# A change to a kernel

A Trainium2 kernel in raw Bass. Each change is traced through the code before it is run; then its result is given, and at the end why.

## The inputs

The reference program's inputs, by name, type and shape:

~~~text
L0_attn_x: float32 [16, 256, 128]
L0_attn_Wq: float32 [4096, 128]
L0_attn_bq: float32 [4096]
L0_attn_Wk: float32 [512, 128]
L0_attn_bk: float32 [512]
L0_attn_Wv: float32 [512, 128]
L0_attn_bv: float32 [512]
L0_attn_Wo: float32 [128, 4096]
L0_attn_bo: float32 [128]
L0_attn_sinks: float32 [64]
L0_ffn_gate_kernel: float32 [128, 16]
L0_ffn_gate_bias: float32 [16]
L0_ffn_w_gate: float32 [16, 128, 64]
L0_ffn_w_up: float32 [16, 128, 64]
L0_ffn_w_down: float32 [16, 64, 128]
L0_ffn_sw_gate: float32 [128, 128]
L0_ffn_sw_up: float32 [128, 128]
L0_ffn_sw_down: float32 [128, 128]
L0_c: float32 [16, 128]
L0_wmod: float32 [128, 768]
L1_attn_wq_lat: float32 [128, 32]
L1_attn_wk_lat: float32 [128, 32]
L1_attn_wv_lat: float32 [128, 32]
L1_attn_wq_heads: float32 [32, 128]
L1_attn_wk_heads: float32 [32, 128]
L1_attn_wv_heads: float32 [32, 128]
L1_attn_w_proj: float32 [128, 128]
L1_attn_b_proj: float32 [128]
L1_ffn_phi_w: float32 [2048, 128]
L1_ffn_phi_b: float32 [2048]
L1_ffn_expert_w: float32 [64, 128, 128]
L1_ffn_expert_b: float32 [64, 128]
L1_c: float32 [16, 128]
L1_wmod: float32 [128, 768]
L2_attn_miu_x: float32 [1, 1, 128]
L2_attn_lambda_: float32 [5, 1, 1, 128]
L2_attn_A_lora: float32 [128, 160]
L2_attn_B_lora: float32 [5, 32, 128]
L2_attn_td_miu: float32 [1, 1, 128]
L2_attn_td_A: float32 [128, 64]
L2_attn_td_B: float32 [64, 128]
L2_attn_u: float32 [2, 64]
L2_attn_Wr: float32 [128, 128]
L2_attn_Wk: float32 [128, 128]
L2_attn_Wv: float32 [128, 128]
L2_attn_Wg: float32 [128, 128]
L2_attn_Wo: float32 [128, 128]
L2_attn_gn_gamma: float32 [128]
L2_attn_gn_beta: float32 [128]
L2_ffn_Wg: float32 [16, 128]
L2_ffn_W1: float32 [16, 128, 128]
L2_ffn_b1: float32 [16, 128]
L2_ffn_W2: float32 [16, 128, 128]
L2_ffn_b2: float32 [16, 128]
L2_ffn_W3: float32 [16, 128, 128]
L2_ffn_b3: float32 [16, 128]
L2_c: float32 [16, 128]
L2_wmod: float32 [128, 768]
L3_attn_Wq: float32 [128, 128]
L3_attn_bq: float32 [128]
L3_attn_Wk: float32 [128, 128]
L3_attn_bk: float32 [128]
L3_attn_Wv: float32 [128, 128]
L3_attn_bv: float32 [128]
L3_attn_Wo: float32 [128, 128]
L3_attn_bo: float32 [128]
L3_ffn_Wg: float32 [8, 128]
L3_ffn_W1: float32 [8, 256, 128]
L3_ffn_W2: float32 [8, 128, 256]
L3_ffn_W3: float32 [8, 256, 128]
L3_c: float32 [16, 128]
L3_wmod: float32 [128, 768]
~~~

## The kernel

This version passes the check below. Parts that the changes do not touch are left out, as marked.

~~~python
from contextlib import ExitStack
import numpy as np
import concourse.bass as bass
from concourse import mybir
F32 = mybir.dt.float32
I32 = mybir.dt.int32
U32 = mybir.dt.uint32
BF16 = mybir.dt.bfloat16
F32R = mybir.dt.float32r
ALU = mybir.AluOpType
ACT = mybir.ActivationFunctionType
AX = mybir.AxisListType.X
P = 128
NB = 16
NT = 32
PHASES = (0, 7)
NEG = -1e30
TW = 11036
# ... lines 19 to 23 left out
L0F = [("gk", 16), ("gb", 16), ("w1", 1024), ("w3", 1024), ("w2", 2048), ("sw1", 128),
# ... lines 25 to 27 left out
SM = [("wlat", 96), ("wq96", 512), ("wk96", 512), ("wv96", 128), ("wproj", 512), ("bproj", 1),
# ... lines 29 to 37 left out
def width(spec):
    return sum(w for _, w in spec)
class Chain:
    def __init__(self, sem):
        self.sem, self.n = sem, 0
    def then(self, inst):
        inst.then_inc(self.sem, 1)
        self.n += 1
        return self.n
# ... lines 47 to 51 left out
        self.sem, self.base = sem, base
    def __call__(self, v):
        return self.sem, self.base + v
def past(e, sig, v):
    if v > 0:
        e.wait_ge(sig.sem, sig.base + v)
def done(inst, sig, when=True):
    if when:
        inst.then_inc(sig.sem, 1)
class Region:
    def __init__(self, ap, width_):
        self.ap, self.w, self.at = ap, width_, 0
    def get(self, n):
        a = self.at
        self.at += n
        assert self.at <= self.w, (self.at, self.w)
        return self.ap[:, a:a + n]
    def many(self, n, w):
        return [self.get(w) for _ in range(n)]
def views(tile, spec, at=0):
# ... lines 72 to 78 left out
def sems(k, kind, **totals):
    out = {}
    for n, total in totals.items():
        key = f"{kind}_{n}"
        if key not in k.counted:
            k.counted[key] = [k.ctx.enter_context(k.nc.semaphore(key)), 0]
        sem, base = k.counted[key]
        out[n] = Sig(sem, base)
        k.counted[key][1] = base + total
    return out
def setup(nc, ctx, dram, out):
# ... lines 90 to 92 left out
    sem = lambda n: ctx.enter_context(nc.semaphore(n))
    one = lambda n: Sig(sem(n), 0)
    k.cd, k.cp, k.ca, k.cq = (Chain(sem(f"s_{n}")) for n in ("dve", "pe", "act", "pool"))
# ... lines 96 to 100 left out
    k.X = sb("X", 4096)
    k.HT = sb("HT", 4096)
    k.W1 = sb("W1", width(L1F))
    k.W2 = sb("W2", width(L2F))
    k.W3 = sb("W3", width(SM))
    k.C_tile = sb("C", width(CONST))
    k.C = views(k.C_tile, CONST)
    k.modT = sb("modT", 4 * 96)
    k.gbbc = sb("gbbc", 2048)
    k.MV = sb("MV", 64)
    k.rs = sb("rs", 64)
    k.T = sb("T", TW)
    k.QK = ctx.enter_context(nc.sbuf_tensor("QK", [P, 5120], F32R))
    k.st6 = sb("st6", 24)
    k.s_aggr, k.s_h, k.s_turned, k.s_xn = one("s_aggr"), one("s_h"), one("s_turned"), one("s_xn")
# ... lines 116 to 119 left out
    k.bank = [ctx.enter_context(nc.psum_tensor(f"ps{i}", [P, 512], F32)) for i in range(8)]
# ... lines 121 to 124 left out
def transpose(k, e, out, in_):
    return e.transpose(out, in_, k.C["ident"])
def stats(k, e, i):
    n = k.n_stats
    k.n_stats += 1
    st = k.st6[:, 6 * (n % 4):6 * (n % 4) + 6]
    past(e, k.s_aggr, n - 3)
    k.cd.then(e.bn_stats(st, k.X[:, i * 128:(i + 1) * 128]))
    k.cd.hold(e)
    e.bn_aggr(k.MV[:, 2 * i:2 * i + 2], st).then_inc(k.s_aggr.sem, 1)
# ... lines 135 to 138 left out
    r.at = width(MODS)
# ... lines 140 to 175 left out
    c.then(e.scalar_tensor_tensor(out=b, in0=g, scalar=-1.0, in1=g, op0=ALU.mult, op1=ALU.max))
# ... lines 177 to 185 left out
    region.at = n
    g.col = k.modT[:, 96 * l + 80:96 * l + 96]
    return g
def gate_rows_dve(k, g, e, *ends):
# ... lines 190 to 192 left out
    for h in range(4):
        past(e, k.s_row, 4 * g.no + h - 1)
        e.tensor_tensor(g.scr[h % 2].rearrange("p (b d) -> p b d", b=4),
                        k.C["ident"].unsqueeze(1).broadcast_to([P, 4, 128]),
                        g.col[:, 4 * h:4 * h + 4].unsqueeze(2).broadcast_to([P, 4, 128]),
                        ALU.mult).then_inc(k.s_diag.sem, 1)
def gate_rows_pe(k, g, e):
    for h in range(4):
        e.wait_ge(*k.s_diag(4 * g.no + h + 1))
        past(e, k.s_rows, 4 * g.no + h - 1)
        e.matmul(k.bank[7 - h % 2][:, :], k.C["ones"], g.scr[h % 2], start=True, stop=True).then_inc(k.s_row.sem, 1)
def gate_rows_act(k, g, e):
    for h in range(4):
        e.wait_ge(*k.s_row(4 * g.no + h + 1))
        e.activation(k.gbbc[:, 512 * h:512 * h + 512], k.bank[7 - h % 2][:, :], ACT.Copy).then_inc(k.s_rows.sem, 1)
def layernorm_plan(k, l, sub, no, region):
    n = K()
    n.no, n.s_c = no, 96 * l + 48 * sub
    n.var = k.MV[:, :].rearrange("p (t c) -> p t c", c=2)[:, :, 1]
    n.mean = k.MV[:, :].rearrange("p (t c) -> p t c", c=2)[:, :, 0]
    n.rstd, n.v1 = k.rs[:, 0:32], k.rs[:, 32:64]
    n0 = region.at
    n.xn = region.many(8, 128)
    region.at = n0
    return n
def layernorm_dve(k, n, e, *ends):
    e.wait_ge(*k.s_aggr(32 * (n.no + 1)))
    for s, v in ends:
        e.wait_ge(s, v)
    e.tensor_scalar(n.v1, n.var, 1e-5, None, ALU.add).then_inc(k.s_var.sem, 1)
    e.wait_ge(*k.s_std(n.no + 1))
    k.cd.then(e.reciprocal(n.rstd, n.v1))
    k.cd.hold(e)
    for i in range(NT):
        if i > 7:
            e.wait_ge(*k.s_turned(32 * n.no + i - 7))
        e.tensor_scalar(n.xn[i % 8], k.X[:, i * 128:(i + 1) * 128], n.mean[:, i:i + 1], n.rstd[:, i:i + 1],
                        ALU.subtract, ALU.mult).then_inc(k.s_xn.sem, 1)
def layernorm_pe(k, n, e):
    for i in range(NT):
        c, j = divmod(i, 4)
        e.wait_ge(*k.s_xn(32 * n.no + i + 1))
        if c > 3:
            e.wait_ge(*k.s_h(16 * n.no + 2 * (c - 3)))
        transpose(k, e, k.bank[c % 4][:, 128 * j:128 * j + 128], n.xn[i % 8]).then_inc(k.s_turned.sem, 1)
def layernorm_act(k, n, e):
    e.wait_ge(*k.s_var(n.no + 1))
    e.activation(n.v1, n.v1, ACT.Sqrt, bias=0.0, scale=1.0).then_inc(k.s_std.sem, 1)
    for b in range(NB):
        c = b // 2
        e.wait_ge(*k.s_turned(32 * n.no + 4 * c + 4))
        e.activation(k.HT[:, b * 256:(b + 1) * 256], k.bank[c % 4][:, (b % 2) * 256:(b % 2) * 256 + 256], ACT.Identity,
                     scale=k.modT[:, n.s_c + 16 + b:n.s_c + 17 + b],
                     bias=k.modT[:, n.s_c + b:n.s_c + b + 1]).then_inc(k.s_h.sem, 1)
def attention_plan(k, l, no, w, t_w):
    a = K()
# ... lines 249 to 507 stand in the diff
    e.wait_ge(*a.t_w)
# ... lines 509 to 519 stand in the diff
    a.l, a.no, a.causal, a.w, a.t_w = l, no, causal, w, t_w
    a.scale = 8 ** -0.5
    a.slots = 4 * NB
    a.w1 = 128 if causal else 256
    a.qT, a.kT = ([k.QK[:, 512 * i + 2560 * j:512 * i + 2560 * j + 512] for i in range(5)] for j in range(2))
    R, G = Region(k.T, TW), Region(k.gbbc, 2048)
    a.PT = R.many(2, 2048)
    a.oT, a.va = R.many(2, 1024), R.many(2, 1024)
    a.whole, a.mb, a.junk = R.many(2, 512), R.many(2, 256), [k.W2[:, 384 * i:384 * i + 384] for i in range(2)]
    a.mx, a.rin = R.many(2, 32), R.many(2, 16)
    a.pick, a.hb = R.get(256).bitcast(BF16), R.get(16).bitcast(BF16)
    a.wo, a.msel, a.rows = R.get(128), R.get(4), [R.many(2, 32) for _ in range(2)]
    a.bga = R.get(16)
    a.mT = [R.get(128).bitcast(BF16) for _ in range(2)]
    a.oN, a.oc, a.yT, a.lats = G.many(2, 256), G.many(2, 256), G.many(2, 256), G.many(2, 256)
    a.far, a.near, a.side = k.bank[0:4], k.bank[4:6], k.bank[6:8]
    a.uses = {}
    for step in heads_steps(a):
        if step[0] not in ("far", "near0", "near1", "mb", "warm"):
            a.uses[step] = len(a.uses)
    n = len(a.uses)
    a.s = sems(k, "h", side=n, free0=(n + 1) // 2, free1=n // 2, far=4 * a.slots, near=4 * a.slots, max=4 * a.slots,
               exp=4 * a.slots, kept=a.slots, high=0 if causal else 4 * NB, low=4 * NB, mb=NB, ready=5)
    return a
def heads_steps(a):
    misc = {0: (("q0", 8), ("k0", 8)), 1: (("out", -9), ("nat0", -5), ("nat1", -5)),
            2: (("mt", 2), ("q1", 6), ("k1", 6)), 3: (("x", -11), ("v", 1), ("back", -7), ("lat", 9))}
    yield "wo", 0
    for s in range(-9, a.slots + 8):
        if 0 <= s < a.slots:
            yield "far", s
        if s == -3:
            yield "warm", 0
        if s % 4 == 2 and 0 <= s + 2 < a.slots:
            yield "mb", (s + 2) // 4
        if 0 <= s + 6 < a.slots:
            yield "near0", s + 6
        if 0 <= s - 1 < a.slots:
            yield "pv", s - 1
        if 0 <= s + 6 < a.slots:
            yield "near1", s + 6
        for step, ahead in misc[s % 4]:
            n = (s + ahead) // 4
            if 0 <= n < NB and (step != "lat" or a.causal):
# ... lines 564 to 566 left out
def heads_part(a, n):
    return a.qT[n // 2 % 5], a.kT[n // 2 % 5]
def heads_room(a, e, step, n):
    u = a.uses[step, n]
    past(e, a.s["free1" if u % 2 else "free0"], u // 2)
    return a.side[u % 2]
def heads_filled(a, e, step, n):
    u = a.uses[step, n]
    e.wait_ge(*a.s["side"](u + 1))
# ... lines 576 to 579 left out
def heads_pe(k, a, e):
    s, w = a.s, a.w
    e.wait_ge(*a.t_w)
    for step, n in heads_steps(a):
# ... lines 584 to 588 left out
        elif step == "far":
# ... lines 590 to 594 left out
            for kt in range(2):
                q0 = 256 - a.w1 if kt else 0
# ... lines 597 to 606 left out
        elif step in ("near0", "near1"):
# ... lines 608 to 619 left out
        elif step == "pv":
            b, c = divmod(n, 4)
            o, pt, v = heads_room(a, e, step, n), a.PT[n % 2], a.va[b % 2]
# ... lines 623 to 627 left out
            for kt in range(2):
                q0 = 256 - a.w1 if kt else 0
# ... lines 630 to 634 left out
        elif step in ("lat", "q0", "q1", "k0", "k1", "v"):
# ... lines 636 to 639 left out
            else:
                e.wait_ge(*k.s_h(16 * a.no + n + 1))
            o = heads_room(a, e, step, n)
            if step == "lat":
                e.matmul(o[0:96, 0:256], w["wlat"], x, start=True, stop=True).then_inc(s["side"].sem, 1)
            elif step == "v":
                wv = w["wv96"][0:96, :] if a.causal else w["v3"]
# ... lines 647 to 661 left out
        elif step in ("nat0", "nat1"):
            qt = int(step[3])
# ... lines 664 to 668 left out
        elif step == "back":
            o = heads_room(a, e, step, n)
            for qt in range(2):
                e.wait_ge(*heads_taken(a, f"nat{qt}", n))
# ... lines 673 to 682 left out
        elif step == "out":
# ... lines 684 to 686 left out
            e.matmul(o[:, 0:256], a.wo, a.oc[n % 2], start=True, stop=True).then_inc(s["side"].sem, 1)
# ... lines 688 to 693 left out
def heads_dve(k, a, e):
    s, w, c_ = a.s, a.w, k.cd
    filled = lambda step, n: s["side"](a.uses[step, n] + 1)
    e.wait_ge(*k.s_h(16 * a.no + 16))
# ... lines 698 to 703 left out
    turned = k.C["ident"].rearrange("p (g c d) -> p c g d", g=2, c=2)
# ... lines 705 to 714 left out
    for step, n in heads_steps(a):
        if step in ("near0", "near1"):
            b, c = divmod(n, 4)
            mx = a.mx[b % 2].rearrange("p (q g c) -> p q g c", q=2, g=4)
            for p in range(2):
                g = 2 * int(step[4]) + p
                e.wait_ge(*s["near"](4 * n + g + 1))
                if a.causal:
# ... lines 723 to 725 left out
                    e.tensor_tensor_reduce(a.junk[p][:, 128:384], a.near[p][:, 128:384], k.C["mcaus"], 1.0, -3.0e38, ALU.add,
                                           ALU.max, mx[:, 1, g, c:c + 1]).then_inc(s["max"].sem, 1)
# ... lines 728 to 730 left out
        elif step in PARTS and not a.causal:
            j, m = int(step[1]), 4 * n + PARTS.index(step)
            past(e, s["low"], m - 1)
            o, free = heads_filled(a, e, step, n)
            bias = w[f"b{step[0]}3"][:, 2 * j:2 * j + 2].unsqueeze(2).broadcast_to([P, 2, 256])
            e.tensor_tensor(a.whole[m % 2].rearrange("p (c t) -> p c t", c=2), o[:, :].rearrange("p (c t) -> p c t", c=2),
                            bias, ALU.add).then_inc(free.sem, 1)
        elif step == "mb":
# ... lines 739 to 741 left out
            if n >= 2:
                e.wait_ge(*filled("mt", n - 2))
# ... lines 744 to 748 left out
        elif step == "pv":
            b, c = divmod(n, 4)
            if b >= 2:
                e.wait_ge(*filled("nat1", b - 2))
            o, free = heads_filled(a, e, step, n)
            e.tensor_copy(a.oT[b % 2][:, 256 * c:256 * c + 256], o[:, 0:256]).then_inc(free.sem, 1)
        elif step == "v":
            v4 = a.va[n % 2].rearrange("p (t h w) -> p t h w", t=2, h=16)
            if n >= 2:
                e.wait_ge(*filled("pv", 4 * n - 5))
            o, free = heads_filled(a, e, step, n)
            p4 = o[:, 0:256].rearrange("p (t h w) -> p t h w", t=2, h=16)
            for j in range(2):
                if a.causal:
                    done(e.tensor_copy(v4[:, j, :, 0:8], p4[:, j]), free, j == 1)
                else:
                    bv = w["bv3"].rearrange("p (h w) -> p h w", h=16)
                    done(e.tensor_tensor(v4[:, j, :, 0:8], p4[:, j], bv, ALU.add), free, j == 1)
        elif step in ("nat0", "nat1"):
            qt = int(step[3])
            o3 = a.oN[n % 2][:, 128 * qt:128 * qt + 128].rearrange("p (h w) -> p h w", w=8)
            if n >= 2:
                e.wait_ge(*filled("back", n - 2))
            o, free = heads_filled(a, e, step, n)
# ... lines 773 to 775 left out
            e.tensor_tensor(o3, n3[:, :, 0:8], a.rin[qt].unsqueeze(2).broadcast_to([P, 16, 8]),
                            ALU.mult).then_inc(free.sem, 1)
        elif step == "wo":
            o, free = heads_filled(a, e, step, n)
            e.tensor_copy(a.wo, o[:, 0:128]).then_inc(free.sem, 1)
        elif step == "x":
            x = k.X[:, n * 256:n * 256 + 256]
            o, free = heads_filled(a, e, step, n)
            e.tensor_tensor(x, x, o[:, 0:256], ALU.add).then_inc(free.sem, 1)
# ... lines 785 to 787 left out
def heads_act(k, a, e):
    s, w = a.s, a.w
    filled = lambda step, n: s["side"](a.uses[step, n] + 1)
    e.wait_ge(*k.s_h(16 * a.no + 16))
    e.wait_ge(*a.t_w)
    for step, n in heads_steps(a):
        if step == "far":
            if n >= 2:
                e.wait_ge(*filled("pv", n - 2))
            for g in range(4):
                e.wait_ge(*s["far"](4 * n + g + 1))
                e.activation(a.PT[n % 2][:, 512 * g:512 * g + 256 + a.w1], a.far[g][:, 0:256 + a.w1], ACT.Exp, bias=0.0,
                             scale=a.scale).then_inc(s["exp"].sem, 1)
        elif step == "lat":
            if n >= 2:
                e.wait_ge(*filled("v", n - 2))
            o, free = heads_filled(a, e, step, n)
            e.activation(a.lats[n % 2][0:96, :], o[0:96, 0:256], ACT.Copy, bias=0.0, scale=1.0).then_inc(free.sem, 1)
        elif step in PARTS:
# ... lines 807 to 809 left out
            sign, mask = k.C["split"][:, at:at + 1], k.C["split"][:, at + 1:at + 2]
            past(e, s["far"], 8 * (2 * n + j - 4))
            if a.causal:
                past(e, s["low"], m - 1)
                o, free = heads_filled(a, e, step, n)
                e.activation(a.whole[m % 2], o[:, :], ACT.Copy, bias=0.0, scale=mask)
                e.activation(dst, o[:, :], ACT.Copy, bias=0.0, scale=sign).then_inc(free.sem, 1)
            else:
                e.wait_ge(*heads_taken(a, step, n))
                e.activation(dst, a.whole[m % 2], ACT.Copy, bias=0.0, scale=sign)
                e.activation(a.whole[m % 2], a.whole[m % 2], ACT.Copy, bias=0.0, scale=mask).then_inc(s["high"].sem, 1)
        elif step == "mt":
            past(e, s["far"], 16 * (n - 1))
            o, free = heads_filled(a, e, step, n)
            e.activation(a.mT[n % 2], o[:, 0:256], ACT.Copy, bias=0.0, scale=1.0).then_inc(free.sem, 1)
        elif step == "out":
            if n >= 2:
                e.wait_ge(*filled("x", n - 2))
            if n == 0:
                e.wait_ge(*s["ready"](5))
            o, free = heads_filled(a, e, step, n)
            e.activation(a.yT[n % 2], o[:, 0:256], ACT.Identity, bias=a.bga[:, n:n + 1],
                         scale=k.modT[:, 96 * a.l + 32 + n:96 * a.l + 33 + n]).then_inc(free.sem, 1)
        elif step == "back":
            if n >= 2:
                e.wait_ge(*filled("out", n - 2))
            o, free = heads_filled(a, e, step, n)
            e.activation(a.oc[n % 2], o[:, 0:256], ACT.Copy, bias=0.0, scale=1.0).then_inc(free.sem, 1)
def heads_pool(k, a, e):
    s = a.s
    e.wait_ge(*k.s_h(16 * a.no + 16))
    e.wait_ge(*a.t_w)
    for i in range(2):
        k.cq.then(e.memset(a.va[i], 0.0))
        k.cq.hold(e)
        e.memset(a.va[i].rearrange("p (h w) -> p h w", w=32)[:, :, 8:9], 1.0).then_inc(s["ready"].sem, 1)
        e.memset(a.mb[i], 0.0).then_inc(s["ready"].sem, 1)
    for step, n in heads_steps(a):
        if step in PARTS:
# ... lines 849 to 883 left out
    r.at = n0
def gate_groups_act(k, f, e):
    e.wait_ge(*f.s["logits"](1))
    e.activation(f.g[0], k.bank[4][:, 0:512], ACT.Exp, bias=0.0, scale=-1.0).then_inc(f.s["gexp"].sem, 1)
def gate_groups_dve(k, f, q):
    c, l, w = k.cd, f.l, f.w
    s, m, g, gr, rk, wt, den, C = f.g
# ... lines 891 to 940 left out
    q.tensor_tensor(f.comb[:, :, 0:16], w3_, bc(den, 16), ALU.mult).then_inc(f.s["comb"].sem, 1)
def moe_plan(k, l, no, gate, t_w, r):
# ... lines 943 to 947 left out
    f.sg, f.h, f.acc, f.ym = r.many(3, 512), r.many(3, 512), r.many(2, 512), r.many(2, 512)
# ... lines 949 to 958 left out
    f.s = sems(k, "f", **totals)
# ... lines 960 to 963 left out
    for sem, v in f.ends:
# ... lines 965 to 1010 left out
def moe_act(k, f, e):
    s, w, l, E = f.s, f.w, f.l, f.E
    gate_groups_act(k, f, e)
    for sem, v in f.ends:
        e.wait_ge(sem, v)
    e.wait_ge(*s["comb"](1))
    for u in range(8 * E):
# ... lines 1018 to 1020 left out
        e.activation(f.sg[u % 3], k.bank[2 * (u % 2)][:, :], ACT.Silu,
                     bias=(w["b1"][:, x_e:x_e + 1] if l == 2 else 0.0), scale=1.0).then_inc(s["silu"].sem, 1)
def moe_dve(k, f, e):
    s, w, l, E, c_ = f.s, f.w, f.l, f.E, k.cd
    for sem, v in f.ends:
# ... lines 1026 to 1032 left out
    at = [None] * 4
    for u in range(8 * E + 1):
# ... lines 1035 to 1045 left out
        if u >= 1:
            d = u - 1
            B, x_e = divmod(d, E)
            A = f.acc[B % 2]
# ... lines 1050 to 1057 left out
            for q in range(2 if two else 1):
                for j in range(4):
# ... lines 1060 to 1065 left out
                    if two:
                        src = ys[j // 2][:, 256 * (j % 2) + 128 * q:256 * (j % 2) + 128 * q + 128]
# ... lines 1068 to 1114 left out
    f.sg, f.kk, f.t, f.cd, f.pr, f.thr, f.mx, f.need, f.c8, f.top = r.many(10, 8)
    f.two, f.run, f.dst, f.pre = r.many(4, 512)
# ... lines 1117 to 1123 left out
    f.sums, f.idx, f.wt = r.get(160), r.get(32), r.get(32)
    f.sil = r.many(3, 512)
    free = Region(k.W1[:, width(L3F):width(L1F)], width(L1F) - width(L3F))
# ... lines 1127 to 1156 left out
    for sem, v in f.ends:
# ... lines 1158 to 1181 left out
        one = f.is_lo[i % 8].rearrange("p (n e) -> p n e", e=8)
# ... lines 1183 to 1214 left out
    for sem, v in f.ends:
# ... lines 1216 to 1219 left out
                     scale=1.0).then_inc(s["taken"].sem, 1)
# ... lines 1221 to 1229 left out
    e.activation(f.E0, f.E0, ACT.Exp, bias=0.0, scale=1.0).then_inc(s["gexp"].sem, 1)
# ... lines 1231 to 1235 left out
        e.activation(f.xT[x % 2], k.bank[6 + x % 2][:, :], ACT.Copy, bias=0.0, scale=1.0).then_inc(s["taken"].sem, 1)
# ... lines 1237 to 1242 left out
    c_, s, banks = k.cd, f.s, (k.bank[5], k.bank[6])
    S, Y, A, E0 = f.S, f.Y, f.A, f.E0
    sg, kk, t, cd, pr, thr, mx, need, c8 = f.sg, f.kk, f.t, f.cd, f.pr, f.thr, f.mx, f.need, f.c8
    e_t = lambda ap: ap.rearrange("p (t e) -> p e t", e=8)
    over = lambda ap: ap.unsqueeze(1).broadcast_to([P, NT, 8])
    for sem, v in f.ends:
# ... lines 1249 to 1292 left out
    half = lambda ap: ap.rearrange("p (x c) -> p x c", x=2)
# ... lines 1294 to 1296 left out
    z, src, dst = 1, f.run, f.dst
# ... lines 1298 to 1302 left out
        src, dst = dst, src
# ... lines 1304 to 1308 left out
    first, among = f.pre[:, 0:256], f.pre[:, 256:512]
# ... lines 1310 to 1319 left out
    c_.then(q.scalar_tensor_tensor(out=Y, in0=Y, scalar=1.0, in1=B, op0=ALU.add, op1=ALU.mult))
# ... lines 1321 to 1331 left out
    at = lambda ap: ap.rearrange("p (t h e) -> p t h e", h=4, e=8)
# ... lines 1333 to 1348 left out
                        ALU.is_equal).then_inc(s["one"].sem, 1)
# ... lines 1350 to 1387 left out
    src = f.E0
# ... lines 1389 to 1431 left out
    f.bias, f.eighths = k.QK[0:16, 0:2048], k.QK[0:16, 2048:2176]
    r.at = n1
# ... lines 1434 to 1437 left out
    r.at = n1
    f.ET = [r.get(8192), f.w["ew"]]
    rw.at = 0
# ... lines 1441 to 1451 left out
    for sem, v in f.t_w:
        e.wait_ge(sem, v)
def soft_pe(k, f, e):
    s, w, bank = f.s1, f.w, k.bank
# ... lines 1456 to 1499 left out
    turn = bank[7]
# ... lines 1501 to 1542 left out
    s, w, bank, c_ = f.s1, f.w, k.bank, k.cd
    turn = bank[7]
# ... lines 1545 to 1564 left out
            e.reciprocal(f.small[4 + d % 2], f.small[2 + d % 2]).then_inc(s["inv"].sem, 1)
# ... lines 1566 to 1584 left out
    e.tensor_scalar(f.sd, mv2[:, :, 1], 1e-5, None, ALU.add).then_inc(s["stats"].sem, 1)
# ... lines 1586 to 1607 left out
            e.tensor_tensor(f.dl[n % 2], bank[n % 3][:, :], f.mb[B % 2], ALU.subtract).then_inc(s["shift"].sem, 1)
# ... lines 1609 to 1612 left out
            e.reciprocal(f.rc[b % 2][:, h], bank[3 + b % 2][:, h]).then_inc(s["inv"].sem, 1)
# ... lines 1614 to 1628 left out
    s, w, bank = f.s1, f.w, k.bank
# ... lines 1630 to 1641 left out
                e.activation(f.L[i % 2][:, 512 * j:512 * j + 512], bank[j][:, :], ACT.Copy).then_inc(s["taken"].sem, 1)
        if i >= 1:
            e.wait_ge(*s["shift"](i))
            e.activation(f.E[(i - 1) % 4], f.E[(i - 1) % 4], ACT.Exp).then_inc(s["exps"].sem, 1)
# ... lines 1646 to 1689 left out
                            bc(f.small[i % 2], 32), ALU.subtract).then_inc(s["shift"].sem, 1)
# ... lines 1691 to 1735 left out
    for sem, v in f.t_w:
        e.wait_ge(sem, v)
def filled(f, B, i):
    return f.s["proj"], 13 * B + i + 1
def taken(f, B, i):
    if i < MIX:
        return f.s["ra"], 7 * B + i + 1
    if i < TDA:
        return f.s["rd"], 6 * B + i - MIX + 1
    if i < GP:
        return f.s["ra"], 7 * B + i - TDA + 3
    return f.s["rd"], 6 * B + 6
# ... lines 1748 to 1759 left out
        for _ in f:
            pass
        for _ in p:
# ... lines 1763 to 1767 left out
        bk = k.bank[4 + u % 3]
# ... lines 1769 to 1861 left out
    bank = lambda i: k.bank[4 + (13 * B + i) % 3]
# ... lines 1863 to 1881 left out
    e.activation(d, d, ACT.Exp, scale=-1.0).then_inc(s["decay"].sem, 1)
# ... lines 1883 to 1928 left out
    w, s, c_ = f.w, f.s, k.cd
    x, dx = k.HT[:, 512 * B:512 * B + 512], f.dxa[B % 2]
    bank = lambda i: k.bank[4 + (13 * B + i) % 3]
# ... lines 1932 to 1953 left out
    s, c_ = f.s, k.cd
# ... lines 1955 to 1971 left out
        R, Kx = f.Rr[i % 2], f.Kr[i % 2]
# ... lines 1973 to 2013 left out
    s, w, c_ = f.s2, f.w, k.cd
# ... lines 2015 to 2056 left out
    e.memset(f.Pq, 1.0).then_inc(f.s["one"].sem, 1)
    e.memset(f.Qq, 1.0).then_inc(f.s["one"].sem, 1)
# ... lines 2059 to 2063 left out
        e.memset(t, 0.0).then_inc(f.s["zero"].sem, 1)
# ... lines 2065 to 2070 left out
        sm = views(k.W3, SM)
# ... lines 2072 to 2228 left out
    at = 0
# ... lines 2230 to 2250 left out
def _layouts(i):
    A = {n: np.asarray(v) for n, v in i.items()}
# ... lines 2253 to 2260 left out
    wk = A["L0_attn_Wk"].reshape(8, 64, 128)
    bk = A["L0_attn_bk"].reshape(8, 64)
# ... lines 2263 to 2285 left out
    col = lambda n: A[n].reshape(-1)
# ... lines 2287 to 2324 left out
~~~

## The check

Each version is built for the chip and then run in the instruction-level simulator with its race detector on. The run must end, and the outputs must be finite and agree with the reference within bounds. A version can fail by a data race, a semaphore race, a deadlock, NaN or inf, wrong values, a read of memory that it has not written, or a refusal by the build. The simulator fills memory that was never written with NaN and refuses most reads of bytes that still belong to an earlier tile. The race detector takes semaphore waits and drains, with what follows from them, as order. Queue order serves between TensorE's matmuls and transposes, except in the row-tile case below; on another engine it does not order a compute instruction's write after an earlier compute instruction's read, whatever the distance. It also counts as data races, when nothing orders them, two engines on one PSUM bank and 32-partition quadrant, reads included; two matmuls from different row tiles of one tiling mode into one bank and quadrant; and two Pool instructions in which different Q7 cores both read or both write the same 16 partitions, the cores being counted from each operand's start partition. A wait on an engine's compute instruction covers its earlier compute instructions. Most reads of SBUF or PSUM bytes last written under another tensor's name are refused, padding included.

## Change 1, to the kernel above

~~~diff
--- before.py
+++ after.py
@@ -249,259 +249,257 @@
     a.l, a.w, a.t_w, a.no = l, w, t_w, no
     a.nG, a.HG, a.d, a.CH = 8, 8, 64, 4
     a.scale = a.d ** -0.5
-    a.per = 2 * a.HG // 4
-    a.groups, a.units = NB * a.nG, NB * a.nG * a.per
-    R, G = Region(k.T, TW), Region(k.gbbc, 2048)
+    a.groups, a.units = NB * a.nG, 2 * NB * a.nG
+    R, G, W = Region(k.T, TW), Region(k.gbbc, 2048), Region(k.W3, width(SM))
     a.qT, a.kT = R.many(2, 1024), R.many(2, 256)
     a.nv = 3
     a.va = G.many(a.nv, 128)
-    a.Pr = R.many(3, 1024) + [G.get(1024)]
-    a.Sm = R.many(3, 1024)
-    a.PT = [k.W3[:, 1024 * i:1024 * i + 1024] for i in range(2)]
-    a.mxs, a.ngs, a.ess, a.dens, a.rins, a.tks = (R.many(4, 4) for _ in range(6))
+    a.Sm = R.many(2, 1536)
+    a.Pr = R.many(2, 1536) + [W.get(1536), k.W2[:, width(L0F):width(L0F) + 1536]]
+    a.PT = W.many(2, 1536)
+    a.mxs, a.ngs, a.ess, a.dens, a.rins, a.tks = (R.many(4, 8) for _ in range(6))
     a.oT = R.many(2, a.CH * 256)
     a.yT = G.get(256)
     a.nsink = R.get(64)
     b_ = k.bank
     a.Sb, a.Tb, a.Ob, a.side, a.acc = b_[0:3], b_[3:5], b_[5], b_[6], b_[7]
-    a.uses = {}
-    for step in attention_steps(a):
-        if step[0] in ("q0", "q1", "kv"):
-            a.uses[step] = len(a.uses)
-    u, tiles = a.units, attention_turns(a, a.units)
-    a.s = sems(k, "a", zero=a.nv, half=2 * u, masked=2 * u, shift=u, sshift=u, exps=u, sexp=u, inv=u, norm=u, turn=tiles,
-               even=(tiles + 1) // 2, odd=tiles // 2, values=u, o=u, side=len(a.uses), free=len(a.uses), out=a.groups,
-               y=NB, yread=NB, x=NB)
+    a.uses = {("q0", 0): 0, ("kv", 0): 1, ("q1", 0): 2}
+    for n in range(1, a.groups):
+        for part in ("q0", "kv", "q1"):
+            a.uses[part, n] = len(a.uses)
+    u = a.units
+    a.s = sems(k, "a", zero=a.nv, half=3 * u, masked=3 * u, shift=u, sshift=u, exps=u, sexp=u, inv=u, norm=2 * u, turn=3 * u,
+               even=2 * u, odd=u, values=u, o=u, side=len(a.uses), free=len(a.uses), out=a.groups, y=NB, yread=NB, x=NB)
     return a
-def attention_steps(a):
-    per, late = a.per, 5
-    before, after = {}, {}
-    for n in range(a.groups):
-        for p, part in enumerate(("q0", "q1", "kv")):
-            before.setdefault(max(0, n * per - 4 + p), []).append((part, n))
-        at = n * per + per - 1 + late
-        after.setdefault(at, []).append(("out", n))
-        if n % a.nG == a.nG - 1:
-            after.setdefault(at + 1, []).append(("x", n))
-    for i in range(a.units + late + 5):
-        first = [("scores", i)] if i < a.units else []
-        if 1 <= i < a.units + 1:
-            first.append(("weigh", i - 1))
-        if 3 <= i < a.units + 3:
-            first.append(("turn", i - 3))
-        yield from before.get(i, []) + first if i == 0 else first + before.get(i, [])
-        if i < a.units:
-            yield ("exps", i)
-        if 4 <= i < a.units + 4:
-            yield ("values", i - 4)
-        yield from after.get(i, [])
-def attention_place(a, i):
-    n, r = divmod(i, a.per)
-    qt, s4 = divmod(r, a.HG // 4)
-    return n, qt, s4, 1 + qt
-def attention_turns(a, i):
-    if i <= 0:
-        return 0
-    n, r = divmod(i, a.per)
-    return n * (a.per + a.per // 2) + r + max(0, r - a.per // 2)
+TURN_LAG = 3
+def attention_rounds(a):
+    for i in range(a.units + 6):
+        at = lambda lag: i - lag if 0 <= i - lag < a.units else None
+        n, odd = divmod(i, 2)
+        ahead = n + 1 if n + 1 < a.groups else None
+        done_ = n - 3 if 0 <= n - 3 < a.groups else None
+        yield i, at, odd, ahead, done_
 def attention_pe(k, a, e):
-    s, w, per = a.s, a.w, a.per
+    s, w = a.s, a.w
     h0 = 16 * a.no
-    turns = lambda i: attention_turns(a, i)
     taken = lambda step, n: a.uses[step, n] + 1
     e.wait_ge(*k.s_h(h0 + 16))
     e.wait_ge(*a.t_w)
-    for step, n in attention_steps(a):
-        if step in ("q0", "q1", "kv"):
-            b, g = divmod(n, a.nG)
-            x = k.HT[:, b * 256:(b + 1) * 256]
-            past(e, s["free"], a.uses[step, n])
-            e.wait_ge(*k.s_h(h0 + b + 1))
-            if step == "kv":
-                e.matmul(a.side[:, 0:256], w["wk"][:, 128 * g:128 * g + 128], x, start=True, stop=True)
-                for j in range(2):
-                    done(e.matmul(a.side[:, 256 + 64 * j:320 + 64 * j], x[:, 128 * j:128 * j + 128],
-                                  w["wv"][:, 64 * g:64 * g + 64], start=True, stop=True), s["side"], j == 1)
+    def project(step, n):
+        b, g = divmod(n, a.nG)
+        x = k.HT[:, b * 256:(b + 1) * 256]
+        past(e, s["free"], a.uses[step, n])
+        if step == "kv":
+            e.matmul(a.side[:, 0:256], w["wk"][:, 128 * g:128 * g + 128], x, start=True, stop=True)
+            for j in range(2):
+                done(e.matmul(a.side[:, 256 + 64 * j:320 + 64 * j], x[:, 128 * j:128 * j + 128],
+                              w["wv"][:, 64 * g:64 * g + 64], start=True, stop=True), s["side"], j == 1)
+        else:
+            j = int(step[1])
+            for c in range(2):
+                done(e.matmul(a.side[:, 256 * c:256 * c + 256],
+                              w["wq"][:, 512 * g + 128 * (2 * j + c):512 * g + 128 * (2 * j + c) + 128], x,
+                              start=True, stop=True), s["side"], c == 1)
+    def scores(i):
+        n, s4 = divmod(i, 2)
+        q, kt = a.qT[n % 2], a.kT[n % 2]
+        e.wait_ge(*s["free"](max(taken(f"q{s4}", n), taken("kv", n))))
+        past(e, s["masked"], 3 * i)
+        for p, qt, j, last in ((0, 0, 0, 0), (1, 1, 0, 0), (0, 0, 1, 0), (0, 1, 0, 0), (1, 1, 1, 1), (0, 1, 1, 1),
+                               (1, 0, 0, 0), (1, 0, 1, 1)):
+            r, c, w_ = slice(64 * p, 64 * p + 64), 2 * s4 + j, 256 if qt else 128
+            o = a.Sb[p][:, 256 * j:256 * j + 256] if qt else a.Sb[2][:, 256 * p + 128 * j:256 * p + 128 * j + 128]
+            done(e.matmul(o, q[r, 256 * c + 128 * qt:256 * c + 128 * qt + 128], kt[r, 0:w_], start=True, stop=True),
+                 s["half"], last)
+    def turn(i):
+        pr = a.Pr[i % 4]
+        for c in range(3):
+            t = 3 * i + c
+            if c == 0:
+                e.wait_ge(*s["norm"](2 * i + 1))
+                past(e, s["odd"], i)
+            elif c == 1:
+                past(e, s["even"], 2 * i)
             else:
-                j = int(step[1])
-                for c in range(2):
-                    done(e.matmul(a.side[:, 256 * c:256 * c + 256],
-                                  w["wq"][:, 512 * g + 128 * (2 * j + c):512 * g + 128 * (2 * j + c) + 128], x,
-                                  start=True, stop=True), s["side"], c == 1)
-        elif step == "scores":
-            i = n
-            n, qt, s4, nk = attention_place(a, i)
-            q, kt, w_ = a.qT[n % 2], a.kT[n % 2], 128 * nk
-            e.wait_ge(*s["free"](max(taken(f"q{s4}", n), taken("kv", n))))
-            for j in range(2):
-                for p in range(2):
-                    half = 2 * i + p
-                    c, r = 2 * s4 + j, slice(64 * p, 64 * p + 64)
-                    if j == 0:
-                        past(e, s["masked"], half - 2)
-                    done(e.matmul(a.Sb[half % 3][:, w_ * j:w_ * j + w_], q[r, 256 * c + 128 * qt:256 * c + 128 * qt + 128],
-                                  kt[r, 0:w_], start=True, stop=True), s["half"], j == 1)
-        elif step == "turn":
-            i = n
-            n, qt, s4, nk = attention_place(a, i)
-            for c in range(nk):
-                t = turns(i) + c
-                bk = a.Tb[t % 2]
-                e.wait_ge(*s["norm"](i + 1))
-                past(e, s["odd"] if t % 2 else s["even"], t // 2)
-                for h in range(4):
-                    done(transpose(k, e, bk[:, 128 * h:128 * h + 128],
-                                   a.Pr[i % 4][:, 256 * h + 128 * c:256 * h + 128 * c + 128]), s["turn"], h == 3)
-        elif step == "values":
-            i = n
-            n, qt, s4, nk = attention_place(a, i)
-            v, pt = a.va[n % a.nv], a.PT[i % 2]
-            e.wait_ge(*s["free"](taken("kv", n)))
-            past(e, s["o"], i)
-            for c in range(nk):
-                t = turns(i) + c
-                e.wait_ge(*s["odd" if t % 2 else "even"](t // 2 + 1))
-                x = pt[:, 512 * c:512 * c + 512].rearrange("p (a r q) -> p r a q", a=2, r=2)
-                for r in range(2):
-                    done(e.matmul(a.Ob[64 * r:64 * r + 64, 0:256], v[:, 64 * c:64 * c + 64], x[:, r],
-                                  start=(c == 0), stop=(c == nk - 1)), s["values"], c == nk - 1 and r == 1)
-        elif step == "out":
+                e.wait_ge(*s["norm"](2 * i + 2))
+                past(e, s["even"], 2 * i + 1)
+            for h in range(4):
+                x = pr[:, 256 * h + 128 * c:256 * h + 128 * c + 128] if c < 2 else pr[:, 1024 + 128 * h:1152 + 128 * h]
+                done(transpose(k, e, a.Tb[t % 2][:, 128 * h:128 * h + 128], x), s["turn"], h == 3)
+    def values(i):
+        v, pt = a.va[i // 2 % a.nv], a.PT[i % 2]
+        past(e, s["o"], i)
+        for c in range(3):
+            e.wait_ge(*(s["odd"](i + 1) if c == 1 else s["even"](2 * i + (2 if c else 1))))
+            x = pt[:, 512 * c:512 * c + 512].rearrange("p (a r q) -> p r a q", a=2, r=2)
+            at, tile = (256, c) if c < 2 else (0, 0)
+            for r in range(2):
+                done(e.matmul(a.Ob[64 * r:64 * r + 64, at:at + 256], v[:, 64 * tile:64 * tile + 64], x[:, r],
+                              start=(c != 1), stop=(c != 0)), s["values"], c == 2 and r == 1)
+    for step in ("q0", "kv", "q1"):
+        project(step, 0)
+    for i, at, odd, ahead, n in attention_rounds(a):
+        if at(0) is not None:
+            scores(i)
+        if odd and ahead is not None:
+            project("kv", ahead)
+        if not odd and n is not None:
             b, g = divmod(n, a.nG)
             past(e, s["x"], b)
-            e.wait_ge(*s["o"]((n + 1) * per))
+            e.wait_ge(*s["o"](2 * n + 2))
             for c in range(a.CH):
                 done(e.matmul(a.acc[:, 0:256], w["wo"][:, (g * a.CH + c) * 128:(g * a.CH + c + 1) * 128],
                               a.oT[n % 2][:, 256 * c:256 * c + 256], start=(g == 0 and c == 0),
                               stop=(g == a.nG - 1 and c == a.CH - 1)), s["out"], c == a.CH - 1)
-        elif step == "x":
+        if at(TURN_LAG) is not None:
+            turn(at(TURN_LAG))
+        if ahead is not None:
+            project("q1" if odd else "q0", ahead)
+        if odd and n is not None and n % a.nG == a.nG - 1:
             e.wait_ge(*s["y"](n // a.nG + 1))
             for j in range(2):
                 done(transpose(k, e, a.acc[:, 128 * j:128 * j + 128], a.yT[:, 128 * j:128 * j + 128]), s["yread"], j == 1)
+        if at(TURN_LAG) is not None:
+            values(at(TURN_LAG))
 def attention_dve(k, a, e):
-    s, w, per, c_ = a.s, a.w, a.per, k.cd
-    turns = lambda i: attention_turns(a, i)
-    filled = lambda step, n: a.uses[step, n] + 1
+    s, w, c_ = a.s, a.w, k.cd
     e.wait_ge(*k.s_h(16 * a.no + 16))
     e.wait_ge(*a.t_w)
     c_.then(e.tensor_scalar(a.nsink, w["sink"], -1.0, None, ALU.mult))
     c_.hold(e)
     e.wait_ge(*s["zero"](a.nv))
-    for step, n in attention_steps(a):
-        if step == "scores":
-            i = n
-            n, qt, s4, nk = attention_place(a, i)
-            w_, g = 128 * nk, n % a.nG
-            mx, ng, tk = a.mxs[i % 4], a.ngs[i % 4], a.tks[i % 4]
+    def project(step, n):
+        g = n % a.nG
+        e.wait_ge(*s["side"](a.uses[step, n] + 1))
+        past(e, s["half"], 6 * (n - 1))
+        if step == "q1":
+            for c in range(2):
+                done(e.tensor_scalar(a.qT[n % 2][:, 512 + 256 * c:768 + 256 * c], a.side[:, 256 * c:256 * c + 256],
+                                     w["bq"][:, 4 * g + 2 + c:4 * g + 3 + c], None, ALU.add), s["free"], c == 1)
+        else:
+            e.tensor_scalar(a.kT[n % 2], a.side[:, 0:256], w["bk"][:, g:g + 1], None, ALU.add)
+            past(e, s["values"], 2 * (n + 1 - a.nv))
+            bv = w["bv"][:, 64 * g:64 * g + 64].unsqueeze(1).broadcast_to([P, 2, 64])
+            e.tensor_tensor(a.va[n % a.nv].rearrange("p (t w) -> p t w", t=2),
+                            a.side[:, 256:384].rearrange("p (t w) -> p t w", t=2), bv, ALU.add).then_inc(s["free"].sem, 1)
+    def mask(i, bank):
+        sm, mx = a.Sm[i % 2], a.mxs[i % 4]
+        e.wait_ge(*s["half"](3 * i + (1 if bank == 1 else 3)))
+        for x in range(4 if bank == 2 else 2):
+            h = x if bank == 2 else 2 * bank + x
+            if bank == 2:
+                o, src, m, col = sm[:, 1024 + 128 * h:1152 + 128 * h], a.Sb[2][:, 128 * x:128 * x + 128], \
+                    k.C["mwin"][:, 128:256], h
+            else:
+                o, src, m, col = sm[:, 256 * h:256 * h + 256], a.Sb[bank][:, 256 * x:256 * x + 256], k.C["mwin"], 4 + h
+            done(e.tensor_tensor_reduce(o, src, m, 1.0, -3.0e38, ALU.add, ALU.max, mx[:, col:col + 1]), s["masked"],
+                 x == (3 if bank == 2 else 1))
+    both = lambda ap: ap.rearrange("p (t h) -> p t h", t=2)
+    for step in ("kv", "q1"):
+        project(step, 0)
+    for i, at, odd, ahead, n in attention_rounds(a):
+        v = at(TURN_LAG + 1)
+        if v is not None:
+            m, s4 = divmod(v, 2)
+            e.wait_ge(*s["values"](v + 1))
+            past(e, s["out"], m - 1)
+            e.tensor_copy(a.oT[m % 2].rearrange("p (s a t q) -> p s t a q", s=2, a=2, t=2)[:, s4],
+                          a.Ob[:, :].rearrange("p (t a q) -> p t a q", t=2, a=2)).then_inc(s["o"].sem, 1)
+        if at(0) is not None:
+            past(e, s["exps"], i - 1)
             past(e, s["shift"], i - 3)
-            mask = k.C["mwin"] if nk == 2 else k.C["mwin"][:, 128:256]
-            sm = a.Sm[i % 3]
-            past(e, s["exps"], i - 2)
-            for p in range(2):
-                bk = a.Sb[(2 * i + p) % 3]
-                e.wait_ge(*s["half"](2 * i + p + 1))
-                for j in range(2):
-                    h = 2 * p + j
-                    done(e.tensor_tensor_reduce(sm[:, 256 * h:256 * h + w_], bk[:, j * w_:j * w_ + w_], mask, 1.0,
-                                                -3.0e38, ALU.add, ALU.max, mx[:, h:h + 1]), s["masked"], j == 1)
-            e.wait_ge(*s["masked"](2 * i + 2))
+            mask(i, 1)
+        if odd and ahead is not None:
+            project("kv", ahead)
+        t = at(TURN_LAG)
+        if t is not None:
+            e.wait_ge(*s["turn"](3 * t + 2))
+            past(e, s["values"], t - 1)
+            e.tensor_copy(a.PT[t % 2][:, 512:1024], a.Tb[(3 * t + 1) % 2][:, :]).then_inc(s["odd"].sem, 1)
+        if at(0) is not None:
+            mask(i, 0)
+            mask(i, 2)
+            ng, tk = a.ngs[i % 4], a.tks[i % 4]
+            q0 = 8 * (i // 2 % a.nG) + 4 * (i % 2)
+            over = lambda ap: ap[:, q0:q0 + 4].unsqueeze(1).broadcast_to([P, 2, 4])
+            e.wait_ge(*s["masked"](3 * i + 3))
             past(e, s["exps"], i - 3)
-            q0 = 8 * g + 4 * s4
-            e.scalar_tensor_tensor(out=ng, in0=mx, scalar=-a.scale, in1=a.nsink[:, q0:q0 + 4], op0=ALU.mult,
+            e.scalar_tensor_tensor(out=both(ng), in0=both(a.mxs[i % 4]), scalar=-a.scale, in1=over(a.nsink), op0=ALU.mult,
                                    op1=ALU.min).then_inc(s["shift"].sem, 1)
             e.wait_ge(*s["shift"](i + 1))
             past(e, s["sexp"], i - 3)
-            e.tensor_tensor(tk, ng, w["sink"][:, q0:q0 + 4], ALU.add).then_inc(s["sshift"].sem, 1)
-        elif step == "weigh":
-            i = n
-            den, rin = a.dens[i % 4], a.rins[i % 4]
-            e.wait_ge(*s["exps"](i + 1))
-            e.wait_ge(*s["sexp"](i + 1))
-            c_.then(e.tensor_tensor(den, den, a.ess[i % 4], ALU.add))
+            e.tensor_tensor(both(tk), both(ng), over(w["sink"]), ALU.add).then_inc(s["sshift"].sem, 1)
+        d = at(1)
+        if d is not None:
+            den, rin = a.dens[d % 4], a.rins[d % 4]
+            e.wait_ge(*s["exps"](d + 1))
+            e.wait_ge(*s["sexp"](d + 1))
+            c_.then(e.tensor_tensor(den, den, a.ess[d % 4], ALU.add))
             c_.hold(e)
-            past(e, s["norm"], i - 3)
+            past(e, s["norm"], 2 * (d - 3))
             e.reciprocal(rin, den).then_inc(s["inv"].sem, 1)
-        elif step == "turn":
-            i = n
-            n, qt, s4, nk = attention_place(a, i)
-            for c in range(nk):
-                t = turns(i) + c
-                if t % 2:
-                    e.wait_ge(*s["turn"](t + 1))
-                    past(e, s["values"], i - 1)
-                    e.tensor_copy(a.PT[i % 2][:, 512 * c:512 * c + 512], a.Tb[1][:, :]).then_inc(s["odd"].sem, 1)
-        elif step == "values":
-            i = n
-            n, qt, s4, nk = attention_place(a, i)
-            o3 = a.oT[n % 2].rearrange("p (c q) -> p c q", c=4)[:, :, 128 * qt:128 * qt + 128]
-            e.wait_ge(*s["values"](i + 1))
-            past(e, s["out"], n - 1)
-            e.tensor_copy(o3[:, 2 * s4:2 * s4 + 2, :],
-                          a.Ob[:, 0:256].rearrange("p (a q) -> p a q", a=2)).then_inc(s["o"].sem, 1)
-        elif step == "q1":
-            g = n % a.nG
-            e.wait_ge(*s["side"](filled(step, n)))
-            past(e, s["half"], 2 * per * (n - 1))
-            for c in range(2):
-                done(e.tensor_scalar(a.qT[n % 2][:, 512 + 256 * c:768 + 256 * c], a.side[:, 256 * c:256 * c + 256],
-                                     w["bq"][:, 4 * g + 2 + c:4 * g + 3 + c], None, ALU.add), s["free"], c == 1)
-        elif step == "kv":
-            g = n % a.nG
-            e.wait_ge(*s["side"](filled(step, n)))
-            past(e, s["half"], 2 * per * (n - 1))
-            e.tensor_scalar(a.kT[n % 2], a.side[:, 0:256], w["bk"][:, g:g + 1], None, ALU.add)
-            past(e, s["values"], per * (n + 1 - a.nv))
-            bv = w["bv"][:, 64 * g:64 * g + 64].unsqueeze(1).broadcast_to([P, 2, 64])
-            e.tensor_tensor(a.va[n % a.nv].rearrange("p (t w) -> p t w", t=2),
-                            a.side[:, 256:384].rearrange("p (t w) -> p t w", t=2), bv, ALU.add).then_inc(s["free"].sem, 1)
-        elif step == "out":
-            b, g = divmod(n, a.nG)
-            if g == a.nG - 1:
+        if odd and ahead is not None:
+            project("q1", ahead)
+        if n is not None and n % a.nG == a.nG - 1:
+            b = n // a.nG
+            if not odd:
                 ga = k.modT[:, 96 * a.l + 32 + b:96 * a.l + 33 + b]
                 e.wait_ge(*s["out"](n + 1))
                 past(e, s["yread"], b)
                 e.tensor_scalar(a.yT, a.acc[:, 0:256], w["bo"], ga, ALU.add, ALU.mult).then_inc(s["y"].sem, 1)
-        elif step == "x":
-            b = n // a.nG
-            x = k.X[:, b * 256:b * 256 + 256]
-            e.wait_ge(*s["yread"](b + 1))
-            e.tensor_tensor(x, x, a.acc[:, 0:256], ALU.add).then_inc(s["x"].sem, 1)
-            e.wait_ge(*s["x"](b + 1))
-            stats(k, e, 2 * b)
-            stats(k, e, 2 * b + 1)
+            else:
+                x = k.X[:, b * 256:b * 256 + 256]
+                e.wait_ge(*s["yread"](b + 1))
+                e.tensor_tensor(x, x, a.acc[:, 0:256], ALU.add).then_inc(s["x"].sem, 1)
+                e.wait_ge(*s["x"](b + 1))
+                stats(k, e, 2 * b)
+                stats(k, e, 2 * b + 1)
 def attention_act(k, a, e):
-    s, w, per = a.s, a.w, a.per
-    turns = lambda i: attention_turns(a, i)
+    s, w = a.s, a.w
     e.wait_ge(*k.s_h(16 * a.no + 16))
     e.wait_ge(*a.t_w)
-    for step, n in attention_steps(a):
-        if step == "exps":
-            i = n
-            w_, pr = 128 * attention_place(a, i)[3], a.Pr[i % 4]
-            e.wait_ge(*s["shift"](i + 1))
-            past(e, s["turn"], turns(i - 3))
-            past(e, s["inv"], i - 3)
-            for h in range(4):
-                done(e.activation(pr[:, 256 * h:256 * h + w_], a.Sm[i % 3][:, 256 * h:256 * h + w_], ACT.Exp,
-                                  bias=a.ngs[i % 4][:, h:h + 1], scale=a.scale,
-                                  accum_out=a.dens[i % 4][:, h:h + 1]), s["exps"], h == 3)
-            e.wait_ge(*s["sshift"](i + 1))
-            e.activation(a.ess[i % 4], a.tks[i % 4], ACT.Exp, bias=0.0, scale=1.0).then_inc(s["sexp"].sem, 1)
-        elif step == "turn":
-            i = n
-            for c in range(attention_place(a, i)[3]):
-                t = turns(i) + c
-                if t % 2 == 0:
-                    e.wait_ge(*s["turn"](t + 1))
-                    past(e, s["values"], i - 1)
-                    e.activation(a.PT[i % 2][:, 512 * c:512 * c + 512], a.Tb[0][:, :], ACT.Copy, bias=0.0,
-                                 scale=1.0).then_inc(s["even"].sem, 1)
-        elif step == "q0":
-            g = n % a.nG
-            e.wait_ge(*s["side"](a.uses[step, n] + 1))
-            past(e, s["half"], 2 * per * (n - 1))
-            for c in range(2):
-                done(e.activation(a.qT[n % 2][:, 256 * c:256 * c + 256], a.side[:, 256 * c:256 * c + 256], ACT.Identity,
-                                  bias=w["bq"][:, 4 * g + c:4 * g + c + 1], scale=1.0), s["free"], c == 1)
+    def project(n):
+        g = n % a.nG
+        e.wait_ge(*s["side"](a.uses["q0", n] + 1))
+        past(e, s["half"], 6 * (n - 1))
+        for c in range(2):
+            done(e.activation(a.qT[n % 2][:, 256 * c:256 * c + 256], a.side[:, 256 * c:256 * c + 256], ACT.Identity,
+                              bias=w["bq"][:, 4 * g + c:4 * g + c + 1], scale=1.0), s["free"], c == 1)
+    def weights(i, first, last):
+        for x in range(first, last):
+            c = 4 + x if x < 4 else x - 4
+            at, w_ = (256 * x, 256) if x < 4 else (1024 + 128 * (x - 4), 128)
+            done(e.activation(a.Pr[i % 4][:, at:at + w_], a.Sm[i % 2][:, at:at + w_], ACT.Exp,
+                              bias=a.ngs[i % 4][:, c:c + 1], scale=a.scale,
+                              accum_out=a.dens[i % 4][:, c:c + 1]), s["exps"], x == 7)
+    def turned(i, c):
+        e.wait_ge(*s["turn"](3 * i + c + 1))
+        if c == 0:
+            past(e, s["values"], i - 1)
+        e.activation(a.PT[i % 2][:, 512 * c:512 * c + 512], a.Tb[(3 * i + c) % 2][:, :], ACT.Copy, bias=0.0,
+                     scale=1.0).then_inc(s["even"].sem, 1)
+    project(0)
+    for i, at, odd, ahead, n in attention_rounds(a):
+        x, t = at(1), at(TURN_LAG)
+        if x is not None:
+            e.wait_ge(*s["shift"](x + 1))
+            past(e, s["turn"], 3 * (x - 3))
+            past(e, s["inv"], x - 3)
+            weights(x, 0, 2)
+        if t is not None:
+            turned(t, 0)
+        if x is not None:
+            weights(x, 2, 3)
+        if t is not None:
+            turned(t, 2)
+        if x is not None:
+            weights(x, 3, 5)
+        if not odd and ahead is not None:
+            project(ahead)
+        if x is not None:
+            weights(x, 5, 8)
+            e.wait_ge(*s["sshift"](x + 1))
+            e.activation(a.ess[x % 4], a.tks[x % 4], ACT.Exp, bias=0.0, scale=1.0).then_inc(s["sexp"].sem, 1)
 def attention_pool(k, a, e):
     s = a.s
     e.wait_ge(*k.s_h(16 * a.no + 16))
@@ -509,11 +507,11 @@
     for v in a.va:
         e.memset(v, 0.0).then_inc(s["zero"].sem, 1)
     for i in range(a.units):
-        w_ = 128 * attention_place(a, i)[3]
-        pr = a.Pr[i % 4].rearrange("p (h t) -> p h t", h=4)[:, :, 0:w_]
         e.wait_ge(*s["inv"](i + 1))
-        e.tensor_tensor(pr, pr, a.rins[i % 4].unsqueeze(2).broadcast_to([P, 4, w_]),
-                        ALU.mult).then_inc(s["norm"].sem, 1)
+        for at, w_, c in ((0, 256, 4), (1024, 128, 0)):
+            pr = a.Pr[i % 4][:, at:at + 4 * w_].rearrange("p (h t) -> p h t", h=4)
+            e.tensor_tensor(pr, pr, a.rins[i % 4][:, c:c + 4].unsqueeze(2).broadcast_to([P, 4, w_]),
+                            ALU.mult).then_inc(s["norm"].sem, 1)
 PARTS = ("q0", "k0", "q1", "k1")
 def heads_plan(k, l, no, causal, w, t_w):
     a = K()
~~~

### Trace

1. Hunks in order.
- Plan: `per` goes; units become 2*128 = 256. `a.Sm` is two of 1536 in `k.T`. `a.Pr` is two in `k.T`, one in `k.W3`, one in `k.W2` past `width(L0F)`. `a.PT` is two of 1536 in `k.W3`. The small tiles widen from 4 to 8 columns. Totals become half 3u, masked 3u, norm 2u, turn 3u, even 2u, odd u.
- `attention_rounds` replaces the step generator.
- PE: `project`, `scores` (both query tiles in one unit, banks `Sb[0..2]`), `turn` (three tiles on `Tb`), `values` (both halves of `Ob`).
- DVE: `project`, `mask` per bank, 8-column softmax arithmetic, odd copies, `oT`, x.
- ACT: `weights` in pieces, `turned` for c = 0 and 2.
- Pool: two multiplies per unit.

2. Space. `k.T` takes 2*1024 + 2*256 = 2560, `Sm` 3072 (5632), `Pr` 3072 (8704), 24*8 = 192 (8896), `oT` 2048 (10944), `nsink` 64 (11008), and TW is 11036. `k.gbbc` takes 384 + 256 = 640 of 2048. `k.W3` must hold 1536 + 3072 = 4608, and `k.W2` must have 1536 past `width(L0F)`. The rest of `SM`, the other specs and any prefetch into those tiles are left out, so they stay undecided.

3. PE `scores`, unit 0. The tuple is (p, qt, j, last). Qt 0 goes to `a.Sb[2][:, 256 * p + 128 * j: ...]`, qt 1 to `a.Sb[p]`. By hand:
- M1 (p0) to Sb[2] 0:128; M2 (p1) to Sb[1] 0:256; M3 (p0) to Sb[2] 128:256; M4 (p0) to Sb[0] 0:256.
- M5 (p1) to Sb[1] 256:512, half = 1; M6 (p0) to Sb[0] 256:512, half = 2.
- M7 (p1) to Sb[2] 256:384; M8 (p1) to Sb[2] 384:512, half = 3.

4. Question: does one bank receive two row tiles with no order? `r = slice(64 * p, 64 * p + 64)` gives K = 64, starting at partition 0 for p0 and 64 for p1. These are different row tiles of one mode. M1 and M3 write Sb[2] from row tile 0, M7 and M8 from row tile 64. All four have 128 output rows, hence all four quadrants.
The waits stand before the loop: `free` and `past(e, s["masked"], 3 * i)`. None stands between M3 and M7. The Trainium skill's PSUM page says that different row tiles cannot access the same PSUM bank at the same time, that software must synchronise them, and that two such writes into the same bank × quadrant raise the collision error. Queue order does not serve across row tiles. Disjoint columns do not help.

5. Could M4, M5 and M6 between them order the pair? M4 and M6 belong to row tile 0, M5 to row tile 64. Each follows its own row tile's stream and none waits on the other. The tensor engine page does describe matmuls starting and ending in program order, so a physical overlap of M3 with M7 looks unlikely. That spacing is neither a semaphore wait nor a drain, and no full-array instruction lies between. The removed form used `a.Sb[half % 3]` with half = 2i+p, so a bank held one p at a time and `masked` stood between holders; the change removes that separation. The pair M3/M7 is unordered in every unit.

6. Between units: `masked` reaches 3 per unit (last of bank 1, bank 0, bank 2). Unit 1 waits for 3, so M8 of unit 0 and M1 of unit 1 are ordered through DVE. `mask(i, 1)` waits `half` 3i+1 and reads only Sb[1] while PE writes other banks; the other two wait 3i+3.

7. `turn`. t = 3i+c, bank t%2. For i = 1: t = 3, 4, 5. c = 0 needs t = 1 copied: odd ≥ 1. c = 1 needs t = 2: even ≥ 2. c = 2 needs t = 3: even ≥ 3. The code waits `i`, `2 * i`, `2 * i + 1`. These agree. The last unit, 255, reaches turn 768 = 3u.

8. `values`. Tiles c = 0, 1 accumulate at 256:512 with start then stop; c = 2 starts at 0:256 after that group has ended, so its clearing of written-bits costs nothing. K is 128 and the two outputs are column tiles in disjoint quadrants. DVE reads `Ob` as (t a q), with t = 1 at 256, matching qt 1; `oT` order (s a t q) gives chunk 2*s4+a. `past(e, s["o"], i)` guards the bank.

9. Softmax columns. Bank 2 fills 0..3 with h = 2p+j; banks 0 and 1 fill 4..7. `weights` takes c = 4+x at 256x, and x-4 at 1024+128(x-4); Pool scales with 4:8 and 0:4. These match. `mask` waits exps i-1 for two `Sm` slots; ACT waits turn 3(x-3) for four `Pr` slots and inv x-3 for `dens`. The rewrite of `ngs` against DVE's own earlier `tk` read is covered by `e.wait_ge(*s["masked"](3 * i + 3))`, a wait on a later DVE instruction.

10. Deadlock. Projections run q0, kv, q1 in the order of `uses`. PE project kv of group n+1 in round 2n+1 needs ACT's q0 of round 2n; DVE takes kv after `mask(i, 1)`, whose exps come from ACT round i-1. PE turn in round i needs norm of unit i-3, whose inv is DVE round i-2. Out of group n runs in round 2n+6, after DVE's `oT` for unit 2n+1 in round 2n+5. The last is group 127 in rounds 260 and 261; range is 262. No cycle appears.

11. Forecast. The arithmetic and counts close; `k.W2` and `k.W3` use rests on unseen lines. The fault is M1/M3 against M7/M8 on Sb[2], met in the first unit on every schedule that the detector considers. A data race is forecast; the remaining doubt is whether the spacing in program order is accepted.

Verdict before the run: it fails with a data race (chance of passing: 30 in 100).

### Result

The version failed with a data race.

~~~text
PsumBankConflict: PSUM bank conflict (core 0): PE WRITE(ps2) and the earlier PE WRITE(ps2) both use PSUM bank 2, partitions 0-31, and nothing orders them: the earlier instruction is PE instruction #66 and engine PE is only synchronized with PE instructions through #61. PSUM collision: two Tensor Engine matmuls from different row tiles (stationary operands at SBUF partitions 0 and 64, tiling mode 64x128) write the same PSUM bank quadrant (partitions 0-127 and 0-127) without ordering. The PE array runs different row tiles of one tiling mode concurrently; on trn2 this is NRT error 1004 (PSUM_COLLISION) at 4 or more fp32 columns per matmul and silently wrong sums at 1-2 columns.
Prior Instruction I-202 :  PE Matmult out=[dt.float32@ps2_set+128:[[512, 128], [1, 128]]] in=[dt.float32@T_set+2048:[[11036, 64], [1, 128]], dt.float32@T_set+256:[[11036, 64], [1, 128]]] start_tensor_calc=True stop_tensor_calc=True tile_size=(64, 128) tile_position=(0, 0) 
Current Instruction I-206 :  PE Matmult out=[dt.float32@ps2_set+256:[[512, 128], [1, 128]]] in=[dt.float32@T_set+708352:[[11036, 64], [1, 128]], dt.float32@T_set+706304:[[11036, 64], [1, 128]]] start_tensor_calc=True stop_tensor_calc=True tile_size=(64, 128) tile_position=(64, 0) 
  Fi
~~~

## Trying a fix

Steps 4 and 5 already found it: I-202 is M3 (columns 128:256 of ps2, position (0, 0)) and I-206 is M7 (256:384, position (64, 0)), PE synchronised only through #61 against #66. The message is cut after "Fi". A wait on `half` at 3i+2 before M7 supplies the order for M1 and M3.

~~~diff
--- before.py
+++ after.py
@@ -308,4 +308,6 @@
         for p, qt, j, last in ((0, 0, 0, 0), (1, 1, 0, 0), (0, 0, 1, 0), (0, 1, 0, 0), (1, 1, 1, 1), (0, 1, 1, 1),
                                (1, 0, 0, 0), (1, 0, 1, 1)):
+            if (p, qt, j) == (1, 0, 0):
+                e.wait_ge(*s["half"](3 * i + 2))
             r, c, w_ = slice(64 * p, 64 * p + 64), 2 * s4 + j, 256 if qt else 128
             o = a.Sb[p][:, 256 * j:256 * j + 256] if qt else a.Sb[2][:, 256 * p + 128 * j:256 * p + 128 * j + 128]
~~~

M6 raises `half` to 3i+2, so the wait before M7 covers M1 and M3; M8 follows the same wait, and its increment is ordered after it. Both counted increments precede the wait in PE order, so it cannot deadlock, and no total changes. `Sb[0]` and `Sb[1]` each keep one row tile, and `masked` separates units. The remaining risk is a hidden conflict over `k.W2` or `k.W3`, whose other uses are left out. Chance of passing: 77 in 100.

The patched version passed the check.

The pass confirms that order between the two row tiles on `Sb[2]` was missing, and that no second fault was hidden behind it in the simulator; the patched version was not run on a chip. The wait is real completion order and cures the fault, but it orders more than needed: `half` at 3i+2 also holds M7 for M4, M5 and M6, which write other banks, so their overlap with M7 is given up. M5's count, 3i+1, already covers M3; it would still hold M7 for M4 and M5 and would free only M6.

## Why change 1 failed

The deciding rule, on the Trainium skill's PSUM page, is that different row tiles may not write one bank and quadrant at once, and software must synchronise them.

The skill measured such writes colliding on chip. Here matmuls on other banks are issued between, and matmuls start in program order, so an actual overlap is doubtful; harm from this spacing is unclear and not run.

The trace in hindsight. Steps 3 to 5 decided it, and they hold: the bank table, the missing wait, and the refusal to count the matmuls between as order.

Step 2's room in `k.W3` and `k.W2` rested on left-out lines. As the patched version keeps that layout and the same turn, values and projection order, its pass settles for the simulator the open doubts over space and deadlock. Step 11's remaining doubt, whether spacing in program order would be accepted, is settled by the message: it is not.

To carry over. When matmuls from different row tiles of one tiling mode, as here with stationary operands at partitions 0 and 64, write one PSUM bank, list bank, quadrants and row tile for each. Between two such writers that share a bank and a quadrant, require a semaphore wait on completion or a drain, even at disjoint columns with other matmuls between.
